# A change to a kernel

A Trainium2 kernel in raw Bass for eight cores. Each change is traced through the code before it is run; then its result is given, and at the end why.

## The inputs

The reference program's inputs, by name, type and shape, before any split over the cores:

~~~text
L0_attn_x: float32 [2, 4096, 2048]
L0_attn_w_dq: float32 [2048, 128]
L0_attn_gamma_q: float32 [128]
L0_attn_w_uq: float32 [128, 2048]
L0_attn_w_dkv: float32 [2048, 192]
L0_attn_gamma_kv: float32 [128]
L0_attn_w_ukv: float32 [128, 1280]
L0_attn_w_o: float32 [4096, 2048]
L0_ffn_w_up: float32 [4096, 2048]
L0_ffn_w_down: float32 [2048, 4096]
~~~

## The kernel

This version passes the check below. Parts that the changes do not touch are left out, as marked.

~~~python
import contextlib
import numpy as np
import ml_dtypes
import concourse.bass as bass
import concourse.mybir as mybir
from concourse.bass_utils import run_bass_kernel_spmd
F32 = mybir.dt.float32
BF16 = mybir.dt.bfloat16
I32 = mybir.dt.int32
AF = mybir.ActivationFunctionType
ALU = mybir.AluOpType
AX = mybir.AxisListType
BFD = ml_dtypes.bfloat16
B, S, D = 2, 4096, 2048
H, NKV = 16, 4
# ... lines 16 to 19 left out
EPS = 1e-5
CSC = float(1.0 / np.sqrt(128.0))
P = 128
NCH = 8
OWN = 8
IFF = 2 * D
NPC = 64
class Counts:
    def __init__(self, at=None):
        self.known = at
        self.at = {}
        self.n = {}
    def up(self, sem, *name, by=1):
        self.n[sem] = self.n.get(sem, 0) + by
        if name:
            self.at[(sem,) + name] = self.n[sem]
    def __call__(self, sem, *name):
        if self.known is None:
            return 1
        return self.known[(sem,) + name]
    def now(self, sem):
        return self.n.get(sem, 0)
# ... lines 42 to 45 left out
        self.n, self.tiles, self.diag, self.first, self.last = n, tiles, diag, first, last
        self.width = max(o + w for _, _, o, w in tiles)
def attention_pairs():
    pairs = []
    for i in range(OWN):
        for g in range(NKV):
# ... lines 52 to 54 left out
            for kt in range(0, 4 * i, 2):
                runs.append(([(kt, 0, 0, 512), (kt + 1, 0, 512, 512)], False))
            for r, (tiles, diag) in enumerate(runs):
                pairs.append(Pair(n, tiles, diag, r == 0, r == len(runs) - 1))
# ... lines 59 to 61 left out
UNIT_AT = {20 + 4 * u: u for u in range(64)}
SUM_AT = {}
for _k in range(48):
    _at = 20 + 16 * _k // 3
    while _at in SUM_AT or PAIRS[_at].diag:
        _at += 1
    SUM_AT[_at] = _k
STREAM = [("x", k) for k in range(32)]
# ... lines 70 to 80 stand in the diff
    LAND[_it] = 16 * _uses[_s]
RING_END = {s: [it for it in STREAM[:N5] if SLOT[it] == s][-1] for s in (3, 4)}
def build_program():
    first = Counts()
    _write(first)
    second = Counts(first.at)
    return _write(second)
def _write(c):
    nc = bass.Bass("TRN2", target_bir_lowering=False,
                   detect_race_conditions=False)
    def din(name, shape, dtype=F32):
        return nc.dram_tensor(name, list(shape), dtype,
                              kind="ExternalInput").ap()
    x_pc = din("x_pc", (32, P, D))
    x_own = din("x_own", (OWN * P, D))
# ... lines 96 to 101 left out
    w_pc = din("w_pc", (NPC, P, D))
# ... lines 103 to 106 left out
    ropeQ = din("ropeQ", (P, OWN * 64))
# ... lines 108 to 112 left out
    out_own = nc.dram_tensor("out_own", [OWN * P, D], F32,
                             kind="ExternalOutput").ap()
    x1_dram = nc.dram_tensor("x1_dram", [4 * P, D], F32,
                             kind="Internal").ap()
    top = contextlib.ExitStack()
    def sem(name):
        return top.enter_context(nc.semaphore(name))
    with top:
# ... lines 121 to 125 left out
        def at(name, cols, dtype, off, rows=P):
            return nc.alloc_sbuf_tensor_at(name, [rows, cols], dtype, offset=off)
        R_W = region(65536)
        R_Q = region(32768)
        R_Y = region(32768)
        R_R = region(24576)
        R_K = region(32768)
        R_I = region(16384)
        R_S = region(4096)
# ... lines 135 to 140 stand in the diff
        E = [at(f"e{i}", 1024, BF16, R_Y + 24576 + 2048 * i) for i in range(3)]
        wuvb = at("wuvb", 8 * CKV, BF16, R_Y + 24576 + 6144)
        o_ = R_W
        xT = [at(f"xT{i}", D, BF16, o_ + 4096 * i) for i in range(6)]
        wdkvb = at("wdkvb", 16 * 192, BF16, o_ + 24576)
        wdqb = at("wdqb", D, BF16, o_ + 30720)
        wuqb = at("wuqb", D, BF16, o_ + 34816)
        qtok = at("qtok", D, BF16, o_ + 38912)
        rkt = [at(f"rkt{i}", 512, F32, o_ + 43008 + 2048 * i) for i in range(2)]
        rqt = at("rqt", OWN * 64, F32, o_ + 47104)
# ... lines 151 to 166 left out
        ksq = at("ksq", D, BF16, R_I)
        qsq = at("qsq", D, BF16, R_I + 4096)
        wuqf = at("wuqf", D, F32, R_I + 8192)
        wuvf = at("wuvf", 8 * CKV, F32, R_S)
        Wp = [at(f"wp{h}", D, BF16, R_W + 4096 * h) for h in range(H)]
        wob = [at(f"wob{i}", D, BF16, R_I + 4096 * i) for i in range(4)]
        Ob = [at(f"ob{i}", 512, BF16, R_S + 1024 * i) for i in range(2)]
        dg = [at(f"dg{i}", 512, BF16, R_S + 2048 + 1024 * i) for i in range(2)]
        hb = [at(f"hb{q}", IFF, BF16, R_W + 8192 * q) for q in range(OWN)]
        y2 = [at(f"y2_{t}", D, F32, R_Y + 8192 * t) for t in range(4)]
        y2 += [at(f"y2_{t + 4}", D, F32, R_Q + 8192 * t) for t in range(4)]
        yt = [at(f"yt{i}", D, F32, R_K + 16384 + 8192 * i) for i in range(2)]
        y1 = y2[0:4] + [yt[t % 2] for t in range(4)]
# ... lines 180 to 186 stand in the diff
        iden = small("iden", P, BF16)
        onesb = small("onesb", P, BF16)
        onesf = small("onesf", P)
        maskb = small("maskb", 32, BF16)
        wsum = small("wsum", NPC)
        wt = small("wt", 4)
        bsA = small("bsA", 60)
        mvA = small("mvA", 20)
        km = small("km", 8)
        qm = small("qm", 8)
        kmx = small("kmx", 1)
        rt = small("rt", 8)
        ex = small("ex", 32)
# ... lines 200 to 206 stand in the diff
        mv1 = small("mv1", OWN * 2)
        bst = small("bst", OWN * 24)
        bst1 = bst
        assert end[0] <= nc.sbuf_usable_end, end[0] - nc.sbuf_usable_end
        ps = top.enter_context(nc.psum_tensor("ps", [P, 4096], F32))
        psb = ps.bitcast(BF16)
        def bank(b):
            return ps[:, b * 512:(b + 1) * 512]
        def bankb(b):
            return psb[:, b * 1024:(b + 1) * 1024]
# ... lines 217 to 223 stand in the diff
        out_stored = sem("out_stored")
        pe1, dve1, act1, pool1 = sem("pe_kv"), sem("dve_kv"), sem("act_kv"), sem("pool_kv")
        pe2, dve2, act2, pool2 = sem("pe_att"), sem("dve_att"), sem("act_att"), sem("pool_att")
        pe3, dve3, act3, pool3 = sem("pe_out"), sem("dve_out"), sem("act_out"), sem("pool_out")
        pe4_, dve4_, act4_, pool4_ = sem("ffn_pe"), sem("ffn_dve"), sem("ffn_act"), sem("ffn_pool")
        NCONST, NWTS = 12 * 16, 2 * 16
        def order(oc):
# ... lines 231 to 233 left out
            else:
                for half in range(2):
                    for q in range(OWN):
                        yield q, half
        T_AFTER_UP = {4: 0, 6: 1}
        T_AFTER_DOWN = {(0, 0): 2, (0, 1): 3, (2, 0): 4, (2, 1): 5, (4, 0): 6, (4, 1): 7}
        def consumed(e, item):
            kind, k = item
            if kind == "x":
                e.wait_ge(pool1, c("pool1", "x", k))
            elif kind == "wo":
                e.wait_ge(pool2, c("pool2", "wo", k))
            elif kind == "ws" and k < 48:
                e.wait_ge(dve2, c("dve2", "ws", k))
            elif kind == "ws":
                e.wait_ge(act3, c("act3", "ws", k))
            else:
                e.wait_ge(pool4_, c("pool", "wq", k))
        def landed(e, item):
            e.wait_ge(ring_landed[SLOT[item]], LAND[item])
        with nc.Block() as blk:
            @blk.sync
            def _(s):
                sources = {"x": x_pc, "wo": wo_pc, "ws": w_pc, "wf": w_pc}
                def piece(item):
                    if PRIOR[item]:
                        consumed(s, PRIOR[item])
                    s.dma_start(out=ring[SLOT[item]][:], in_=sources[item[0]][item[1]]
                                ).then_inc(ring_landed[SLOT[item]], 16)
                def residual(t):
                    s.dma_start(out=y1[t][:], in_=x_own[t * P:(t + 1) * P, :]).then_inc(xres_landed[t], 16)
                for item in STREAM[:N5]:
                    piece(item)
                consumed(s, RING_END[3])
# ... lines 268 to 302 stand in the diff
                s.wait_ge(out_stored, 16 * OWN)
            @blk.gpsimd
            def _(p):
                p.dma_start(out=wdkvb[:], in_=wdkv_t).then_inc(wts, 16)
                p.dma_start(out=wdqb[:], in_=wdq_t).then_inc(wts, 16)
                for n in range(32):
                    landed(p, ("x", n))
                    if n >= 4:
                        p.wait_ge(pe1, c("pe1", "x", n - 4))
                    src = ring[SLOT[("x", n)]]
# ... lines 313 to 320 left out
                for n in range(32):
# ... lines 322 to 324 left out
                    elif n == 0:
                        p.wait_ge(pe1, c("pe1", "qn", NCH - 1))
                    p.tensor_copy(wob[n % 4][:], ring[SLOT[("wo", n)]][:]).then_inc(pool2, 1)
                    c.up("pool2", "wo", n)
                def clip(n):
                    if n >= 8:
                        p.wait_ge(pe4_, c("pe", "w", n - 8))
                    elif n == 4:
                        p.wait_ge(dve3, c("dve3", "xint", 7))
                        p.wait_ge(spilled[2], 16)
                        p.wait_ge(spilled[3], 16)
                    p.wait_ge(dve4_, c("dve", "wint", n))
                    p.tensor_scalar(wq[n % 8][:], ringi[SLOT[("wf", n)]][:], 1.0, -1.0,
                                    op0=ALU.min, op1=ALU.max).then_inc(pool4_, 1)
                    c.up("pool", "wq", n)
                for t in range(OWN):
                    p.wait_ge(dve3, c("dve3", "xint", t))
                    p.wait_ge(pe3, c("pe3", "out", t, 3))
# ... lines 343 to 365 stand in the diff
                def main(r, k):
                    at0 = (r % 2) * 1024
                    if r == 0 and k == 0:
                        e.wait_ge(wts, NWTS)
                    if r >= 2 and k == 0:
                        e.wait_ge(dve1, c("dve1", "z", r - 2))
                    n = 4 * r + k
# ... lines 373 to 386 left out
                def turn(r):
# ... lines 388 to 393 left out
                    for j in range(4):
                        e.transpose(bankb(4)[:, j * P:(j + 1) * P], zt[:, (4 * r + j) * P:(4 * r + j + 1) * P], iden[:])
                        e.transpose(psb[64:128, 4 * 1024 + 512 + j * P:4 * 1024 + 512 + (j + 1) * P],
                                    krb[:, j * 64:(j + 1) * 64], iden[:])
                    e.transpose(bankb(7)[:, 0:P], cqb[:], iden[:]).then_inc(pe1, 1)
                    c.up("pe1", "T", r)
                def knope(r):
# ... lines 401 to 403 left out
                    e.matmul(bank(5), wukb[:, 0:128], zT[:], start=True, stop=True)
                    e.matmul(bank(6), wukb[:, 128:256], zT[:], start=True, stop=True).then_inc(pe1, 1)
                    c.up("pe1", "kn", r)
                def uq(r):
                    e.wait_ge(dve1, c("dve1", "cqT", r))
                    e.matmul(bank(7), cqT[:], wuqb[:, 1536:2048], start=True, stop=True)
                    e.wait_ge(act1, c("act1", "kn", r))
                    e.wait_ge(dve1, c("dve1", "kr", r))
                    for k in range(3):
                        i = e.matmul(bank(4 + k), cqT[:], wuqb[:, k * 512:(k + 1) * 512], start=True, stop=True)
                    i.then_inc(pe1, 1)
                    c.up("pe1", "uq", r)
                def knorm(r):
                    e.wait_ge(dve1, c("dve1", "qrope", r))
                    e.wait_ge(act1, c("act1", "ksq", r))
                    for g in range(NKV):
                        i = e.matmul(bank(7), selb[:, 3 - g:131 - g], ksq[:, g * 512:(g + 1) * 512], start=g == 0, stop=g == 3)
                    i.then_inc(pe1, 1)
                    c.up("pe1", "kn2", r)
                def qturn(r):
                    e.wait_ge(act1, c("act1", "uq", r, 2))
                    for h in range(H):
                        i = e.transpose(bankb(5 + h // 8)[:, h % 8 * P:(h % 8 + 1) * P], qtok[:, h * P:(h + 1) * P], iden[:])
                    i.then_inc(pe1, 1)
                    c.up("pe1", "qT", r)
                def qnorm(r):
                    e.wait_ge(act1, c("act1", "qsq", r))
                    for g in range(NKV):
                        i = e.matmul(bank(5), selb[:, 3 - g:131 - g], qsq[:, g * 512:(g + 1) * 512], start=g == 0, stop=g == 3)
# ... lines 433 to 451 left out
                e.matmul(bank(4)[:, 0:32], onesf[0:4, :], ex[0:4, :], start=True, stop=True).then_inc(pe1, 1)
# ... lines 453 to 493 left out
                def sums(n):
# ... lines 495 to 497 left out
                    for b in range(4):
                        i = e.matmul(bank(7)[:, b:b + 1], Ob[n % 2][0:1, b * P:(b + 1) * P], onesb[0:1, 0:1],
# ... lines 500 to 502 left out
                def spread(n):
                    e.wait_ge(dve2, c("dve2", "dg", n))
                    e.matmul(bank(7), onesb[:], dg[n % 2][:], start=True, stop=True).then_inc(pe2, 1)
# ... lines 506 to 526 left out
                def out(t, k):
                    if t:
                        e.wait_ge(dve3, c("dve3", "y", t - 1, k))
                    elif k == 0:
# ... lines 531 to 533 left out
                    for h in range(H):
                        i = e.matmul(bank(k), Q4[t][:, h * P:(h + 1) * P], Wp[h][:, k * 512:(k + 1) * 512],
# ... lines 536 to 538 left out
                def xturn(t):
                    e.wait_ge(pool3, c("pool3", "xq", t))
                    if t:
                        e.wait_ge(dve3, c("dve3", "xT", t - 1))
                        e.wait_ge(act3, c("act3", "xT", t - 1))
                    else:
                        e.wait_ge(dve3, c("dve3", "su"))
                    for half in range(2):
                        for b in range(8):
                            dc = half * 8 + b
                            i = e.transpose(bankb(6 + half)[:, b * P:(b + 1) * P], xqT[t][:, dc * P:(dc + 1) * P], iden[:])
                        i.then_inc(pe3, 1)
                        c.up("pe3", "xT", t, half)
                for t in range(OWN):
                    for k in range(4):
                        out(t, k)
                        if t == 0 and k == 0:
                            e.wait_ge(dve3, c("dve3", "wtu"))
                            e.matmul(bank(7)[:, 0:2], onesf[:], wt[:, 0:2], start=True, stop=True).then_inc(pe3, 1)
                            c.up("pe3", "su")
                        if k == 0 and t >= 2:
                            xturn(t - 2)
# ... lines 561 to 572 stand in the diff
                            e.wait_ge(act4_, c("act", "hT", q - 1, 3))
                        for b in range(8):
                            k = r * 8 + b
                            i = e.transpose(bankb(bnk)[:, b * P:(b + 1) * P], hb[q][:, k * P:(k + 1) * P], iden[:])
                        i.then_inc(pe4_, 1)
                        c.up("pe", "hT", q, r)
                def matmuls(q, act_of, chunk, start, stop, last, *name):
                    for k in range(16):
                        n = chunk * 4 + k // 4
                        if k % 4 == 0:
                            e.wait_ge(pool4_, c("pool", "wq", n))
                        i = e.matmul(bank(q), act_of(k), wq[n % 8][:, k % 4 * 512:(k % 4 + 1) * 512],
                                     start=start and k == 0, stop=stop and k == 15)
                        if last and k % 4 == 3 and k < 15:
                            i.then_inc(pe4_, 1)
                            c.up("pe", "w", n)
                    i.then_inc(pe4_, 1)
                    c.up("pe", *name)
                    if last:
# ... lines 592 to 598 stand in the diff
                        if q < 4:
                            e.wait_ge(dve3, c("dve3", "y", 7, q))
                        elif q == 6:
                            e.wait_ge(dve3, c("dve3", "xT", 7))
# ... lines 603 to 618 stand in the diff
                        if ic == 7 and q in T_AFTER_UP:
                            hturn(T_AFTER_UP[q])
                for oc in range(4):
                    for q, half in order(oc):
                        if half == 0 and oc:
                            e.wait_ge(dve4_, c("dve", "y", oc - 1, q))
                        elif half == 0:
                            e.wait_ge(act4_, c("act", "hT", q, 3))
                            e.wait_ge(dve4_, c("dve", "hT", q, 2))
                        matmuls(q, lambda k: hb[q][:, (half * 16 + k) * P:(half * 16 + k + 1) * P],
                                8 + oc * 2 + half, half == 0, half == 1, q == 7, "down", oc, q, half)
                        if oc == 0 and (q, half) in T_AFTER_DOWN:
                            hturn(T_AFTER_DOWN[(q, half)])
            @blk.vector
            def _(v):
# ... lines 634 to 636 left out
                def own1():
                    v.wait_ge(dve1, c.now("dve1"))
                v.wait_ge(consts, NCONST)
                done1(v.tensor_scalar(wukb[:], wukf[:], gkc[:], None, op0=ALU.mult))
                done1(v.tensor_scalar(wuqb[:], wuqf[:], gqc[:], None, op0=ALU.mult))
                w3 = ap3(wuvf, 0, [[1024, P], [P, 8], [1, P]])
                done1(v.tensor_tensor(w3, w3, ap3(gbc, 0, [[P, P], [0, 8], [1, P]]), op=ALU.mult))
# ... lines 644 to 646 left out
                done1(v.tensor_tensor(ap3(wuvb, 0, [[1024, P], [P, 8], [1, P]]), w3,
                                      ap3(gw0, 0, [[8, P], [1, 8], [0, P]]), op=ALU.subtract), "weights")
                def norm(r):
# ... lines 650 to 661 left out
                    done1(v.tensor_scalar(var, var, float(EPS), None, op0=ALU.add), "var", r)
                    rk = rkt[r % 2]
                    v.wait_ge(rk_landed[r % 2], 16 * (r // 2 + 1))
                    done1(v.tensor_tensor(ap3(kt1, 0, [[256, P], [128, 2], [64, 2], [1, 64]]),
                                          ap3(ps, at0 + P, [[4096, P], [512, 2], [192, 2], [1, 64]]),
                                          ap3(rk, 0, [[512, P], [128, 2], [64, 2], [1, 64]]), op=ALU.mult))
                    for odd in range(2):
                        done1(v.tensor_tensor(ap3(kt2, odd, [[256, P], [128, 2], [64, 2], [2, 32]]),
                                              ap3(ps, at0 + P + 1 - odd, [[4096, P], [512, 2], [192, 2], [2, 32]]),
                                              ap3(rk, 256 + odd, [[512, P], [128, 2], [64, 2], [2, 32]]), op=ALU.mult))
# ... lines 672 to 674 left out
                    done1(v.tensor_tensor(krb[:], kt1[:], kt2[:], op=ALU.add), "krope", r)
                    v.wait_ge(act1, c("act1", "rstd", r))
                    for k, o_ in enumerate(spots):
                        dst = zt[:, (4 * r + k) * P:(4 * r + k + 1) * P] if k < 4 else cqb[:]
                        done1(v.tensor_scalar(dst, ps[:, o_:o_ + P], mvA[:, 2 * k:2 * k + 1], mvA[:, 2 * k + 1:2 * k + 2],
                                              op0=ALU.subtract, op1=ALU.mult), *(("z", r) if k == 4 else ()))
# ... lines 681 to 749 left out
                def weigh(n):
# ... lines 751 to 754 left out
                    done2(v.reciprocal(r_, bank(7)[:, 0:4]))
                    v.wait_ge(dve2, c.now("dve2"))
                    if n >= 2:
                        v.wait_ge(pe2, c("pe2", "bc", n - 2))
                    done2(v.tensor_tensor(ap3(dg[n % 2], 0, [[512, P], [P, 4], [1, P]]),
                                          ap3(iden, 0, [[P, P], [0, 4], [1, P]]),
                                          ap3(rec, n % 2 * 4, [[8, P], [1, 4], [0, P]]), op=ALU.mult), "dg", n)
                def normed(n):
                    v.wait_ge(pe2, c("pe2", "bc", n))
                    v.wait_ge(dve2, c("dve2", "o", n))
                    done2(v.tensor_tensor(Q4[n // 4][:, n % 4 * 512:(n % 4 + 1) * 512], Ob[n % 2][:], bank(7), op=ALU.mult),
                          "ot", n)
                def wunit(u):
                    v.wait_ge(pe2, c("pe2", "wunit", u))
                    done2(v.tensor_copy(Wp[u // 4][:, u % 4 * 512:(u % 4 + 1) * 512], bank(6)), "wp", u)
                def wsums(k):
                    item = ("ws", k)
                    landed(v, item)
                    done2(v.tensor_reduce(wsum[:, k:k + 1], ring[SLOT[item]][:], axis=AX.X, op=ALU.add,
                                          apply_absolute_value=True), "ws", k)
# ... lines 775 to 790 left out
                def done3(ins, *name):
                    ins.then_inc(dve3, 1)
                    c.up("dve3", *name)
                def own3():
                    v.wait_ge(dve3, c.now("dve3"))
                def done(ins, *name):
                    ins.then_inc(dve4_, 1)
                    c.up("dve", *name)
                def scale(out, k, dn, own):
                    dn(v.tensor_scalar(sc[:, k:k + 1], out, float(EPS), None, op0=ALU.max))
                    own()
                    dn(v.reciprocal(sc[:, 16 + k:17 + k], sc[:, k:k + 1]))
                    own()
                def wint(n):
                    landed(v, ("wf", n))
                    s_ = SLOT[("wf", n)]
                    done(v.tensor_scalar(ringi[s_][:], ring[s_][:], (rsupv if n < 32 else rsdnv)[:], None, op0=ALU.mult),
                         "wint", n)
                def wmean(which, s, rs, dn, own, *name):
                    dn(v.tensor_scalar(s[:], bank(7)[:, 0:1], 1.0 / float(IFF * D), float(EPS), op0=ALU.mult, op1=ALU.max))
                    own()
                    dn(v.reciprocal(rs[:], s[:]), *name)
                    own()
                def xcopy(t):
                    v.wait_ge(pe3, c("pe3", "xT", t, 0))
# ... lines 816 to 821 stand in the diff
                    for k in range(4):
                        cols = y1[t][:, k * 512:(k + 1) * 512]
                        v.wait_ge(pe3, c("pe3", "out", t, k))
                        v.wait_ge(xres_landed[t], 16)
                        done3(v.tensor_tensor(cols, bank(k), cols, op=ALU.add), "y", t, k)
                        own3()
                        done3(v.bn_stats(bst1[:, t * 24 + k * 6:t * 24 + k * 6 + 6], cols))
                        if t == 0 and k == 1:
                            v.wait_ge(pe3, c("pe3", "su"))
                            wmean("su", supv, rsupv, done3, own3, "su")
                        if k == 1 and t >= 2:
                            xcopy(t - 2)
                    own3()
                    m_, r_ = mv1[:, 2 * t:2 * t + 1], mv1[:, 2 * t + 1:2 * t + 2]
                    done3(v.bn_aggr(mv1[:, 2 * t:2 * t + 2], bst1[:, t * 24:t * 24 + 24]))
                    own3()
                    done3(v.tensor_scalar(r_, r_, float(EPS), None, op0=ALU.add), "var", t)
                    v.wait_ge(act3, c("act3", "rstd", t))
                    done3(v.tensor_scalar(y1[t][:], y1[t][:], m_, r_, op0=ALU.subtract, op1=ALU.mult), "x1", t)
                    own3()
                    done3(v.tensor_reduce(sc[:, 32 + t:33 + t], y1[t][:], axis=AX.X, op=ALU.max, apply_absolute_value=True))
                    own3()
                    scale(sc[:, 32 + t:33 + t], t, done3, own3)
                    if t >= 2:
# ... lines 846 to 886 stand in the diff
                        v.wait_ge(res_landed[q - 4], 16)
                    cols = y2[q][:, oc * 512:(oc + 1) * 512]
# ... lines 889 to 915 stand in the diff
                            down(oc, q)
                        for n in wint_after.get((oc, q), ()):
                            wint(n)
                        if oc == 3:
                            own()
                            done(v.bn_aggr(mv[:, q * 2:q * 2 + 2], bst[:, q * 24:q * 24 + 24]))
                            own()
                            done(v.tensor_scalar(mv[:, q * 2 + 1:q * 2 + 2], mv[:, q * 2 + 1:q * 2 + 2], float(EPS), None,
                                                 op0=ALU.add), "mv", q)
                            v.wait_ge(act4_, c("act", "rstd", q))
                            own()
                            done(v.tensor_scalar(y2[q][:], y2[q][:], mv[:, q * 2:q * 2 + 1], mv[:, q * 2 + 1:q * 2 + 2],
                                                 op0=ALU.subtract, op1=ALU.mult), "out", q)
            @blk.scalar
            def _(a):
# ... lines 931 to 942 left out
                def rstd(r):
# ... lines 944 to 946 left out
                    a.wait_ge(act1, c.now("act1"))
                    done1(a.activation(var, var, AF.Exp, scale=-0.5), "rstd", r)
                def qcopy(r):
                    a.wait_ge(pe1, c("pe1", "qT", r))
                    done1(a.activation(Q4[r][:, 1024:2048], bankb(6), AF.Copy))
                    a.wait_ge(act1, c.now("act1"))
# ... lines 953 to 956 left out
                def keys(r):
                    a.wait_ge(pe1, c("pe1", "kn", r))
                    for odd in range(2):
                        done1(a.activation(ap3(Kf, r * D + odd * 512, [[NCH * D, 64], [1024, 2], [1, 512]]),
                                           ap3(ps, 5 * 512, [[4096, 64], [512, 2], [1, 512]], 64 * odd), AF.Copy),
                              *(("kn", r) if odd else ()))
                    a.wait_ge(act1, c.now("act1"))
# ... lines 964 to 967 left out
                def queries(r):
# ... lines 969 to 971 left out
                    for k in range(3):
                        done1(a.activation(ap3(qtok, 32 * k, [[D, P], [P, H], [1, 32]]),
                                           ap3(ps, (4 + k) * 512, [[4096, P], [32, H], [1, 32]]), AF.Copy), "uq", r, k)
# ... lines 975 to 988 left out
                a.wait_ge(act1, c.now("act1"))
                done1(a.activation(rt[0:4, :], rt[0:4, :], AF.Exp, scale=0.5), "root")
                a.wait_ge(dve1, c("dve1", "negB"))
                for k, p_ in enumerate(PAIRS):
# ... lines 993 to 996 left out
                    a.activation(E[k % 3][:, 0:p_.width], ps[:, at0:at0 + p_.width], AF.Exp, scale=CSC,
                                 bias=negB[:, p_.n:p_.n + 1]).then_inc(act2, 1)
                    c.up("act2", "exp", k)
                def done3(ins, *name):
                    ins.then_inc(act3, 1)
                    c.up("act3", *name)
                def wsums(k):
                    item = ("ws", k)
                    landed(a, item)
                    done3(a.activation(ring[SLOT[item]][:], ring[SLOT[item]][:], AF.Abs, accum_out=wsum[:, k:k + 1]), "ws", k)
# ... lines 1007 to 1013 stand in the diff
                    if t >= 2:
                        xcopy(t - 2)
                    r_ = mv1[:, 2 * t + 1:2 * t + 2]
                    a.wait_ge(dve3, c("dve3", "var", t))
                    done3(a.activation(r_, r_, AF.Ln))
                    a.wait_ge(act3, c.now("act3"))
                    done3(a.activation(r_, r_, AF.Exp, scale=-0.5), "rstd", t)
                    for k in rest.get(t, ()):
                        wsums(k)
                    if t >= 4:
                        a.wait_ge(dve3, c("dve3", "x1", t))
                        a.dma_start(out=x1_dram[(t - 4) * P:(t - 3) * P, :], in_=y1[t][:]).then_inc(spilled[t - 4], 16)
                xcopy(6)
                xcopy(7)
# ... lines 1028 to 1052 stand in the diff
                    done(a.activation(var, var, AF.Ln))
                    a.wait_ge(act4_, c.now("act"))
                    done(a.activation(var, var, AF.Exp, scale=-0.5), "rstd", q)
    return nc
def _own_rows(cc):
    return (512 * np.arange(OWN)[:, None] + 4 * np.arange(P)[None, :] + cc).reshape(-1)
def _host_inputs(inputs, core):
    s, cc = core // 4, core % 4
# ... lines 1061 to 1066 left out
    up = np.asarray(inputs["L0_ffn_w_up"], np.float32)
# ... lines 1068 to 1075 left out
    own = _own_rows(cc)
    cols = np.concatenate([96 * np.arange(H)[:, None] + 32 * k + np.arange(32)[None, :] for k in range(3)]
# ... lines 1078 to 1094 left out
    tq = np.stack([Cq[own], Sq[own]]).reshape(2, OWN, P, QR).transpose(2, 1, 0, 3).reshape(P, OWN * 64)
# ... lines 1096 to 1099 left out
    return {
        "x_pc": x_pc,
        "x_own": np.ascontiguousarray(xs[own]),
        "wdq_t": np.ascontiguousarray(w_dq.reshape(16, P, CQ).transpose(1, 0, 2).reshape(P, 16 * CQ)),
        "wdkv_t": np.ascontiguousarray(w_dkv.reshape(16, P, CKV + KR).transpose(1, 0, 2).reshape(P, 16 * (CKV + KR))),
        "wuq_p": np.ascontiguousarray(w_uq[:, cols]),
# ... lines 1106 to 1129 left out
~~~

## The check

Each version is built for the chip and then run in the instruction-level simulator with its race detector on. The run must end, and the outputs must be finite and agree with the reference within bounds. A version can fail by a data race, a semaphore race, a deadlock, NaN or inf, wrong values, a read of memory that it has not written, or a refusal by the build. The simulator fills memory that was never written with NaN and refuses most reads of bytes that still belong to an earlier tile.

## Change 1, to the kernel above

~~~diff
--- before.py
+++ after.py
@@ -70,11 +70,22 @@
 for k in range(16):
     STREAM += [("wo", 2 * k), ("ws", 3 * k), ("wo", 2 * k + 1), ("ws", 3 * k + 1), ("ws", 3 * k + 2)]
 N5 = len(STREAM)
-STREAM += [("ws", k) for k in range(48, 64)] + [("wf", k) for k in range(NPC)]
+for k in range(48, 64):
+    STREAM.append(("ws", k))
+    if k in (53, 56, 59, 62):
+        STREAM.append(("wf", (k - 53) // 3))
+STREAM += [("wf", k) for k in range(4, NPC)]
+N3 = STREAM.index(("wf", 7))
 SLOT, LAND, PRIOR = {}, {}, {}
-_uses, _user = [0] * 5, [None] * 5
+_uses, _user = [0] * 7, [None] * 7
+_last3 = [(p - N5) % 3 for p in range(N3 - 3, N3)]
 for _p, _it in enumerate(STREAM):
-    _s = _p % 5 if _p < N5 else (_p - N5) % 3
+    if _p < N5:
+        _s = _p % 5
+    elif _p < N3:
+        _s = (_p - N5) % 3
+    else:
+        _s = ([5, 6] + _last3)[(_p - N3) % 5]
     SLOT[_it], PRIOR[_it] = _s, _user[_s]
     _uses[_s] += 1
     _user[_s] = _it
@@ -135,6 +146,7 @@
         Q4 = [at(f"q4_{i}", D, BF16, R_Q + 4096 * i) for i in range(OWN)]
         ring = [at(f"ring{i}", D, F32, R_R + 8192 * i) for i in range(3)]
         ring += [at(f"ring{i + 3}", D, F32, R_Y + 8192 * i) for i in range(2)]
+        ring += [at(f"ring{i + 5}", D, F32, R_I + 8192 * i) for i in range(2)]
         ringi = [r.bitcast(I32) for r in ring]
         Kf = at("kf", NCH * D, BF16, R_K)
         zt = at("zt", S, BF16, R_Y + 16384)
@@ -180,7 +192,6 @@
         xqT = [at(f"xqT{t}", D, BF16, R_Q + 4096 * t) for t in range(OWN)]
         wq = [at(f"wq{i}", D, BF16, R_K + 4096 * i) for i in range(8)]
         ints = [at(f"ints{i}", D, I32, R_I + 8192 * i) for i in range(2)]
-        rl = [at(f"rl{i}", 512, F32, R_S + 2048 * i) for i in range(2)]
         def small(name, cols, dtype=F32):
             nbytes = cols * (2 if dtype == BF16 else 4)
             return at(name, cols, dtype, region((nbytes + 31) // 32 * 32))
@@ -200,7 +211,8 @@
         negB = small("negB", 32)
         rec = small("rec", 8)
         supv, rsupv, sdnv, rsdnv = small("supv", 1), small("rsupv", 1), small("sdnv", 1), small("rsdnv", 1)
-        srow1, srow2 = small("srow1", OWN), small("srow2", OWN)
+        sq1, sq127, srow2 = small("sq1", OWN), small("sq127", OWN), small("srow2", OWN)
+        up128, dn128 = small("up128", 1), small("dn128", 1)
         hm = small("hm", OWN * 8)
         sc = small("sc", 48)
         mv = small("mv", OWN * 2)
@@ -217,7 +229,7 @@
         consts = sem("consts_landed")
         wts = sem("weights_landed")
         rk_landed = [sem(f"rk_landed{i}") for i in range(2)]
-        ring_landed = [sem(f"ring_landed{i}") for i in range(5)]
+        ring_landed = [sem(f"ring_landed{i}") for i in range(7)]
         xres_landed = [sem(f"xres_landed{t}") for t in range(OWN)]
         spilled = [sem(f"x1_spilled{t}") for t in range(4)]
         res_landed = [sem(f"res_landed{t}") for t in range(4)]
@@ -268,35 +280,22 @@
                 consumed(s, RING_END[4])
                 residual(0)
                 residual(1)
-                for k in (48, 49):
-                    piece(("ws", k))
+                for item in STREAM[N5:N5 + 2]:
+                    piece(item)
                 s.wait_ge(pe2, c("pe2", "pv", len(PAIRS) - 1))
                 s.wait_ge(pe2, c("pe2", "wunit", 63))
                 residual(2)
                 residual(3)
-                for k in range(50, 54):
-                    piece(("ws", k))
+                for item in STREAM[N5 + 2:N5 + 6]:
+                    piece(item)
                 residual(4)
                 residual(5)
-                for k in range(54, 64):
-                    piece(("ws", k))
-                piece(("wf", 0))
-                piece(("wf", 1))
-                s.wait_ge(dve3, c("dve3", "xint", 4))
-                s.wait_ge(spilled[0], 16)
-                residual(6)
-                piece(("wf", 2))
-                s.wait_ge(dve3, c("dve3", "xint", 5))
-                s.wait_ge(spilled[1], 16)
-                residual(7)
-                for k in range(3, 39):
-                    piece(("wf", k))
-                s.wait_ge(pe4_, c("pe", "up", 7, 7))
-                for t in range(4):
-                    s.wait_ge(spilled[t], 16)
-                    s.dma_start(out=y2[4 + t][:], in_=x1_dram[t * P:(t + 1) * P, :]).then_inc(res_landed[t], 16)
-                for k in range(39, NPC):
-                    piece(("wf", k))
+                for item in STREAM[N5 + 6:]:
+                    if item == ("wf", 7):
+                        s.wait_ge(pool3, c("pool3", "xq", 6))
+                    elif item == ("wf", 8):
+                        s.wait_ge(pool3, c("pool3", "xq", 7))
+                    piece(item)
                 for t in range(OWN):
                     s.wait_ge(dve4_, c("dve", "out", t))
                     s.dma_start(out=out_own[t * P:(t + 1) * P, :], in_=y2[t][:]).then_inc(out_stored, 16)
@@ -343,23 +342,13 @@
                     p.tensor_scalar(xqT[t][:], ints[t % 2][:], 127.0, -127.0,
                                     op0=ALU.min, op1=ALU.max).then_inc(pool3, 1)
                     c.up("pool3", "xq", t)
-                    for n in {5: (0, 1), 6: (2,), 7: (3,)}.get(t, ()):
+                    for n in {2: (0,), 3: (1,), 4: (2,), 5: (3,)}.get(t, ()):
                         clip(n)
-                for n in range(4, 32):
-                    clip(n)
-                def hround(q):
-                    for half in range(2):
-                        p.wait_ge(dve4_, c("dve", "hint", q, half))
-                        p.tensor_scalar(hb[q][:, half * D:(half + 1) * D], ints[half][:], 127.0, -127.0,
-                                        op0=ALU.min, op1=ALU.max).then_inc(pool4_, 1)
-                        c.up("pool", "h", q, half)
-                for n in range(32, 35):
-                    clip(n)
-                for q in range(OWN):
-                    hround(q)
-                    for n in {0: (35,), 4: (36, 37, 38, 39)}.get(q, ()):
-                        clip(n)
-                for n in range(40, NPC):
+                    if t in (4, 5):
+                        p.wait_ge(spilled[t - 4], 16)
+                        p.dma_start(out=y1[t + 2][:], in_=x_own[(t + 2) * P:(t + 3) * P, :]
+                                    ).then_inc(xres_landed[t + 2], 16)
+                for n in range(4, NPC):
                     clip(n)
             @blk.tensor
             def _(e):
@@ -561,12 +550,15 @@
                 def hturn(q):
                     for r in range(4):
                         bnk = (q + r % 2) % 8
-                        e.wait_ge(pool4_, c("pool", "h", q, r // 2))
+                        if r < 2:
+                            e.wait_ge(dve4_, c("dve", "hround", q))
+                        else:
+                            e.wait_ge(act4_, c("act", "hround", q))
                         if r >= 2:
                             e.wait_ge(*((act4_, c("act", "hT", q, r - 2)) if r % 2 else (dve4_, c("dve", "hT", q, r - 2))))
                         elif r == 1:
                             if q < 7:
-                                e.wait_ge(act4_, c("act", "relu", 7, q + 1))
+                                e.wait_ge(dve4_, c("dve", "h", 7, q + 1))
                             else:
                                 e.wait_ge(dve4_, c("dve", "y", 0, 0))
                         elif q:
@@ -592,7 +584,7 @@
                         c.at[("pe", "w", n)] = c.now("pe")
                 def up(ic, q):
                     if ic:
-                        e.wait_ge(act4_, c("act", "relu", ic - 1, q))
+                        e.wait_ge(dve4_, c("dve", "h", ic - 1, q))
                     else:
                         e.wait_ge(dve3, c("dve3", "xT", q))
                         e.wait_ge(act3, c("act3", "xT", q))
@@ -603,16 +595,17 @@
                         elif q == 7:
                             e.wait_ge(dve4_, c("dve", "sd"))
                     matmuls(q, lambda k: xqT[q][:, k * P:(k + 1) * P], ic, True, True, q == 7, "up", ic, q)
-                xturn(6)
                 for q in range(OWN):
-                    if q == 4:
+                    up(0, q)
+                    if q == 0:
+                        xturn(6)
+                    if q == 3:
                         xturn(7)
-                    if q == 6:
+                    if q == 5:
                         e.wait_ge(dve3, c("dve3", "wtd"))
                         e.wait_ge(act3, c("act3", "xT", 7))
                         e.matmul(bank(7)[:, 0:2], onesf[:], wt[:, 2:4], start=True, stop=True).then_inc(pe4_, 1)
                         c.up("pe", "sd")
-                    up(0, q)
                 for ic in range(1, 8):
                     for q in range(OWN):
                         up(ic, q)
@@ -816,6 +809,8 @@
                     done3(v.tensor_copy(xqT[t][:, 0:1024], bankb(6)), "xT", t)
                 v.wait_ge(dve2, c.now("dve2"))
                 done3(v.memset(wt[:], 0.0))
+                done3(v.memset(up128[:], 128.0))
+                done3(v.memset(dn128[:], -128.0))
                 own3()
                 done3(v.tensor_reduce(wt[:, 0:1], wsum[:, 0:32], axis=AX.X, op=ALU.add), "wtu")
                 for t in range(OWN):
@@ -846,41 +841,44 @@
                         v.wait_ge(pool3, c("pool3", "xq", t - 2))
                     done3(v.tensor_scalar(ints[t % 2][:], y1[t][:], sc[:, 16 + t:17 + t], 127.0, op0=ALU.mult, op1=ALU.mult),
                           "xint", t)
-                    done3(v.tensor_scalar(srow1[:, t:t + 1], sc[:, t:t + 1], supv[:], 1.0 / 127.0, op0=ALU.mult, op1=ALU.mult),
-                          "xrow", t)
-                    for n in {5: (0, 1), 6: (2,), 7: (3,)}.get(t, ()):
+                    done3(v.tensor_scalar(sq1[:, t:t + 1], sc[:, t:t + 1], supv[:], 1.0 / 127.0, op0=ALU.mult, op1=ALU.mult))
+                    for n in {2: (0,), 3: (1,), 4: (2,), 5: (3,)}.get(t, ()):
                         wint(n)
-                xcopy(6)
+                own3()
+                done3(v.tensor_tensor(sq1[:], sq1[:], sq1[:], op=ALU.mult))
+                own3()
+                done3(v.tensor_scalar(sq127[:], sq1[:], 127.0, None, op0=ALU.mult))
                 v.wait_ge(act3, c("act3", "ws", 63))
                 done3(v.tensor_reduce(wt[:, 2:3], wsum[:, 32:64], axis=AX.X, op=ALU.add), "wtd")
-                xcopy(7)
-                v.wait_ge(pe4_, c("pe", "sd"))
-                wmean("sd", sdnv, rsdnv, done, lambda: v.wait_ge(dve4_, c.now("dve")), "sd")
+                own3()
                 def own():
                     v.wait_ge(dve4_, c.now("dve"))
                 def square(ic, q):
-                    k = ic * OWN + q
-                    v.wait_ge(act4_, c("act", "relu", ic, q))
+                    v.wait_ge(pe4_, c("pe", "up", ic, q))
                     cols = hb[q][:, ic * 512:(ic + 1) * 512]
-                    done(v.tensor_tensor(cols, rl[k % 2][:], rl[k % 2][:], op=ALU.mult), "h", ic, q)
+                    done(v.scalar_tensor_tensor(cols, bank(q), 0.0, bank(q), op0=ALU.max, op1=ALU.mult), "h", ic, q)
                     own()
                     done(v.tensor_reduce(hm[:, q * 8 + ic:q * 8 + ic + 1], cols, axis=AX.X, op=ALU.max))
                 def hround(q):
                     own()
                     done(v.tensor_reduce(sc[:, 40 + q:41 + q], hm[:, q * 8:q * 8 + 8], axis=AX.X, op=ALU.max))
                     own()
-                    scale(sc[:, 40 + q:41 + q], 8 + q, done, own)
+                    done(v.tensor_scalar(sc[:, 8 + q:9 + q], sc[:, 40 + q:41 + q], sq1[:, q:q + 1], float(EPS),
+                                         op0=ALU.mult, op1=ALU.max))
+                    own()
+                    done(v.reciprocal(sc[:, 24 + q:25 + q], sc[:, 8 + q:9 + q]))
+                    own()
+                    done(v.tensor_scalar(sc[:, 24 + q:25 + q], sc[:, 24 + q:25 + q], sq127[:, q:q + 1], None, op0=ALU.mult),
+                         "hscale", q)
                     done(v.tensor_scalar(srow2[:, q:q + 1], sc[:, 8 + q:9 + q], sdnv[:], 1.0 / 127.0, op0=ALU.mult, op1=ALU.mult))
                     own()
-                    for half in range(2):
-                        if q:
-                            v.wait_ge(pool4_, c("pool", "h", q - 1, half))
-                        done(v.tensor_scalar(ints[half][:], hb[q][:, half * D:(half + 1) * D], sc[:, 24 + q:25 + q], 127.0,
-                                             op0=ALU.mult, op1=ALU.mult), "hint", q, half)
+                    done(v.tensor_scalar(hb[q][:, 0:D], hb[q][:, 0:D], sc[:, 24 + q:25 + q], 128.0, op0=ALU.mult, op1=ALU.add),
+                         "hround", q)
                 def hcopy(q):
                     for r in (0, 2):
                         v.wait_ge(pe4_, c("pe", "hT", q, r))
-                        done(v.tensor_copy(hb[q][:, r * 1024:(r + 1) * 1024], bankb(q)), "hT", q, r)
+                        done(v.tensor_scalar(hb[q][:, r * 1024:(r + 1) * 1024], bankb(q), 128.0, None, op0=ALU.subtract),
+                             "hT", q, r)
                 def down(oc, q):
                     v.wait_ge(pe4_, c("pe", "down", oc, q, 1))
                     if oc == 0 and q >= 4:
@@ -889,27 +887,36 @@
                     done(v.scalar_tensor_tensor(cols, bank(q), srow2[:, q:q + 1], cols, op0=ALU.mult, op1=ALU.add), "y", oc, q)
                     own()
                     done(v.bn_stats(bst[:, q * 24 + oc * 6:q * 24 + oc * 6 + 6], cols))
+                wint_at = {(0, 0): (4, 5), (0, 1): (6,), (0, 2): (7,), (7, 2): (36, 37), (7, 4): (38, 39)}
+                for ic in range(1, 7):
+                    for k in range(4):
+                        wint_at[ic, 2 * k] = (4 * (ic + 1) + k,)
+                for k in range(4):
+                    wint_at[6, 2 * k + 1] = (32 + k,)
                 for ic in range(8):
                     for q in range(OWN):
-                        if ic == 7:
-                            for n in {0: (32, 33, 34), 1: (35,)}.get(q, ()):
-                                wint(n)
-                        elif q % 2 == 0:
-                            wint(4 * (ic + 1) + q // 2)
+                        for n in wint_at.get((ic, q), ()):
+                            wint(n)
                         square(ic, q)
-                        if ic == 7:
+                        if ic == 0 and q == 1:
+                            xcopy(6)
+                        elif ic == 0 and q == 3:
+                            xcopy(7)
+                        elif ic == 0 and q == 6:
+                            v.wait_ge(pe4_, c("pe", "sd"))
+                            wmean("sd", sdnv, rsdnv, done, own, "sd")
+                        elif ic == 7:
                             hround(q)
                             if q >= 2:
                                 hcopy(q - 2)
-                            for n in {3: (36, 37), 4: (38, 39)}.get(q, ()):
-                                wint(n)
                 down(0, 0)
                 hcopy(6)
                 down(0, 1)
                 hcopy(7)
-                wint_after = {(0, 5): (40, 41), (0, 6): (42, 43), (0, 7): (44, 45, 46, 47, 48, 49, 50),
-                              (1, 1): (51,), (1, 2): (52,), (1, 3): (53,), (1, 4): (54,), (1, 7): (55, 56, 57, 58),
-                              (2, 0): (59,), (2, 1): (60,), (2, 2): (61,), (2, 3): (62,), (2, 7): (63,)}
+                wint_after = {(0, 2): (40,), (0, 3): (41,), (0, 4): (42,), (0, 5): (43,), (0, 6): (44,),
+                              (0, 7): (45, 46, 47, 48, 49, 50, 51, 52),
+                              (1, 1): (53,), (1, 2): (54,), (1, 3): (55,), (1, 4): (56,), (1, 7): (57, 58, 59, 60),
+                              (2, 1): (61,), (2, 2): (62,), (2, 3): (63,)}
                 for oc in range(4):
                     for q in range(OWN):
                         if oc or q >= 2:
@@ -1007,7 +1014,7 @@
                 def xcopy(t):
                     a.wait_ge(pe3, c("pe3", "xT", t, 1))
                     done3(a.activation(xqT[t][:, 1024:2048], bankb(7), AF.Copy), "xT", t)
-                rest = {-1: (48, 49), 0: (50, 51, 52), 1: (53, 54, 55), 2: (56, 57, 58), 3: (59, 60, 61), 4: (62, 63)}
+                rest = {-1: (48, 49), 0: (50, 51, 52), 1: (53, 54), 2: (55,), 3: (56, 57), 4: (58, 59), 5: (60, 61, 62), 6: (63,)}
                 for k in rest[-1]:
                     wsums(k)
                 for t in range(OWN):
@@ -1028,25 +1035,27 @@
                 def done(ins, *name):
                     ins.then_inc(act4_, 1)
                     c.up("act", *name)
-                def relu(ic, q):
-                    k = ic * OWN + q
-                    a.wait_ge(pe4_, c("pe", "up", ic, q))
-                    if k >= 2:
-                        a.wait_ge(dve4_, c("dve", "h", (k - 2) // OWN, (k - 2) % OWN))
-                    if k < OWN:
-                        a.wait_ge(dve3, c("dve3", "xrow", q))
-                    done(a.activation(rl[k % 2][:], bank(q), AF.Relu, scale=srow1[:, q:q + 1]), "relu", ic, q)
+                def hround(q):
+                    a.wait_ge(dve4_, c("dve", "hscale", q))
+                    done(a.activation(hb[q][:, D:IFF], hb[q][:, D:IFF], AF.Relu, scale=sc[:, 24 + q:25 + q], bias=up128[:]),
+                         "hround", q)
                 def hcopy(q):
                     for r in (1, 3):
                         a.wait_ge(pe4_, c("pe", "hT", q, r))
-                        done(a.activation(hb[q][:, r * 1024:(r + 1) * 1024], bankb((q + 1) % 8), AF.Copy), "hT", q, r)
-                for ic in range(8):
-                    for q in range(OWN):
-                        relu(ic, q)
-                        if ic == 7 and q in T_AFTER_UP:
-                            hcopy(T_AFTER_UP[q])
-                for q in range(2, 8):
-                    hcopy(q)
+                        done(a.activation(hb[q][:, r * 1024:(r + 1) * 1024], bankb((q + 1) % 8), AF.Relu, bias=dn128[:]),
+                             "hT", q, r)
+                def reload(t):
+                    a.wait_ge(pe4_, c("pe", "up", 7, 2 * t + 1))
+                    a.wait_ge(spilled[t], 16)
+                    a.dma_start(out=y2[4 + t][:], in_=x1_dram[t * P:(t + 1) * P, :]).then_inc(res_landed[t], 16)
+                for q in range(OWN):
+                    hround(q)
+                    if q >= 2:
+                        hcopy(q - 2)
+                        if q < 6:
+                            reload(q - 2)
+                hcopy(6)
+                hcopy(7)
                 for q in range(OWN):
                     var = mv[:, q * 2 + 1:q * 2 + 2]
                     a.wait_ge(dve4_, c("dve", "mv", q))
~~~

### Trace

1. Inventory, in diff order.
 - STREAM interleaves wf0-3 among ws48-63. From wf7 (N3), slots rotate over [5, 6] plus the last three.
 - Ring tiles 5 and 6 at R_I, R_I+8192. `rl` is removed. `sq1`, `sq127`, `up128`, `dn128` are added. `ring_landed` grows to 7.
 - Sync: residual(6), residual(7) and the x1 reloads leave, and waits on xq 6 and xq 7 come before wf7 and wf8.
 - Pool: clips 0-3 at t=2..5, two x_own DMAs, `hround` gone.
 - PE: `hturn` and `up` waits change. xturn(6) moves inside up(0,·).
 - Vector: constants, `sq1`, PSUM-reading `square`, new `hround`, `hcopy` subtracting 128, new wint schedule.
 - Scalar: new `rest`, `hround`, `hcopy` with bias, `reload`.

2. Stream slots. Positions after N5: ws48-53 = 0-5, wf0 = 6, ws54-56 = 7-9, wf1 = 10, ws57-59 = 11-13, wf2 = 14, ws60-62 = 15-17, wf3 = 18, ws63 = 19, wf4-6 = 20-22, wf7 = 23. `STREAM[N5 + 2:N5 + 6]` is still ws50-53. wf7 takes slot 5, wf8 slot 6, and wf9-11 reuse positions 20-22 oldest first. Each later wf n has PRIOR wf n-5. LAND follows the same table.

3. Does the interleaving deadlock? wf0's PRIOR is ws51 (ACT, t=0), and wint(0) is at t=2. ws56 (slot 0) waits for clip(0), which Pool does at t=2, and ACT wants ws56 at t=3. wf2 waits for ws57 (ACT t=3), and DVE wants it at t=4. wf3 waits for ws60, which ACT takes at t=5 after "rstd" 5; DVE has issued "var" 5 before its wint(3). ws62, ahead of wf3, waits for clip(2) at Pool's t=4. Every producer comes earlier, so no cycle.

4. Ring 5 and 6 overlie `ints`. ints[0]'s last reader is xq 6 and ints[1]'s is xq 7. The lines `s.wait_ge(pool3, c("pool3", "xq", 6))` and the one for 7 precede wf7 and wf8. The removed `hround` was the only later user of `ints`. Closed.

5. residual(6) and residual(7) on Pool. y1[6] is yt[0], last used by t=4. Pool waited for xint 4 before xq 4, and `p.wait_ge(spilled[t - 4], 16)` covers the spill's read. DVE's t=6 waits for xres_landed[6], and Pool reaches that DMA without needing t=6. The wq 4-7 bytes over yt remain guarded by clip(4)'s waits on xint 7, spilled[2] and spilled[3].

6. PE start of the FFN. up(0,0) needs wq 0-3, clipped by t=5. xturn(6) fills banks 6 and 7, and DVE's xcopy(6) follows square(0,1), whose up(0,1) is behind xturn(6) without needing its result. xturn(7) after up(0,3) waits for the t=6 copies. "sd" into bank 7 waits for ACT's xT 7. up(0,6) waits for DVE's xT 7, and up(0,7) for "sd", which DVE produces after square(0,6). This order runs.

7. wint schedule. wint(13) at (2,2) needs wf13, PRIOR wf8; clip(8) waits for w 0 from up(0,7). wint(37) at (7,2) needs clip(32), which waits for w 24 of up(6,7). wint(45) after down(0,7) needs clip(40) and w 32. wint(53) at (1,1) needs clip(48) and w 40, in chunk 10, the first half for oc 1. The printed branch of `order` takes half 0 for all q first; its condition is left out, so this count rests on oc 1 taking that branch. wint(63) needs clip(58), w 50, also chunk 12. No cycle appears.

8. End of up. DVE's hcopy(0) at (7,2) needs hturn(0), which follows up(7,4); that needs only h(6,4). hturn(0) r=1 writes bank 1 after `c("dve", "h", 7, q + 1)`. hcopy(2) at (7,4) needs hturn(2) after down(0,0) half 0, whose weights 32-35 were prepared in ic 6. hturn(3) after half 1 needs wint 38 and 39, issued at (7,4) earlier. hturn(6) r=1 waits for h(7,7), before DVE's hcopy(6). Runs.

9. Rounding. sc[24+q] becomes 127·sq1/max(hmax·sq1, EPS), so the product plus 128 lies in 128..255, where bf16 spacing is 1. The bf16 output therefore rounds to integers, and `hcopy` removes 128. ACT's Relu changes nothing on non-negative values. DVE takes columns 0:D, read by r 0 and 1; ACT takes D:IFF, read by r 2 and 3; the `hturn` waits match. `sq1` and `sq127` are covered by the `own3()` after "wtd", and `up128` by ACT's wait on "hscale".

10. Reload. y2[4+t] overlies xqT[2t] and xqT[2t+1]. The wait on up(7, 2t+1) plus in-order matmuls covers both readers, and `spilled[t]` covers the DRAM source. Closed.

11. `square`, operand by operand: `v.scalar_tensor_tensor(cols, bank(q), 0.0, bank(q), op0=ALU.max, op1=ALU.mult)`. in0 is 512 fp32 of PSUM bank q, the scalar is an immediate, and in1 is the same PSUM bank. Is that legal? The Trainium skill's PSUM page says a Vector instruction may take at most one tensor input from PSUM; given two, the chip reads the second as zeros and raises no error. The listed exceptions are pointer scalars and two match pairs; this is neither. The old code had ACT put Relu into `rl` in SBUF and squared that. Other printed Vector ops on PSUM, such as `normed` (`Ob`, bank(7)) and `down` (bank(q), `cols`), pair PSUM with SBUF.

12. Consequence. This instruction runs 64 times, on every up tile. If it is refused, the build stops. If it is accepted with the measured behaviour, max(x,0)·0 = 0 for all h, hm is 0, EPS keeps the reciprocal finite, and the whole FFN contribution vanishes: wrong values. Whether the build enforces the rule is not stated by the skill page, which reports only the silicon result.

13. Space: the new small tiles add about 100 bytes and the ring tiles reuse R_I. Nothing there.

14. Weighing. Ordering, slots and arithmetic close. The two-PSUM operand is certain on every schedule, and a build check meets it before any value exists. The forecast is a refusal at build for an operand the hardware rules do not allow, with wrong values as the alternative if the builder lets it through.

Verdict before the run: the build refuses it (chance of passing: 17 in 100).

### Result

The version was refused by the build.

~~~text
AssertionError: scalar_tensor_tensor: in0 and in1 cannot both be in PSUM; an instruction reads at most one non-scalar input from PSUM (copy one to SBUF first)
  line 96, in build_program: _write(first)
  line 625, in _write: @blk.vector
  line 900, in _: square(ic, q)
  line 859, in square: done(v.scalar_tensor_tensor(cols, bank(q), 0.0, bank(q), op0=ALU.max, op1=ALU.mult), "h", ic, q)
~~~

## Trying a fix

Step 11 found this fault: the AssertionError names `scalar_tensor_tensor` in `square(ic, q)`, where in0 and in1 are both `bank(q)`. The repair needs one fp32 SBUF intermediate; R_S still has `rl`'s place, and a Vector max keeps ReLU off ACT. `down` and `normed` already pair PSUM with SBUF.

~~~diff
--- before.py
+++ after.py
@@ -193,4 +193,5 @@
         wq = [at(f"wq{i}", D, BF16, R_K + 4096 * i) for i in range(8)]
         ints = [at(f"ints{i}", D, I32, R_I + 8192 * i) for i in range(2)]
+        rl = at("rl", 512, F32, R_S)
         def small(name, cols, dtype=F32):
             nbytes = cols * (2 if dtype == BF16 else 4)
@@ -857,5 +858,7 @@
                     v.wait_ge(pe4_, c("pe", "up", ic, q))
                     cols = hb[q][:, ic * 512:(ic + 1) * 512]
-                    done(v.scalar_tensor_tensor(cols, bank(q), 0.0, bank(q), op0=ALU.max, op1=ALU.mult), "h", ic, q)
+                    done(v.tensor_scalar(rl[:], bank(q), 0.0, None, op0=ALU.max))
+                    own()
+                    done(v.tensor_tensor(cols, rl[:], rl[:], op=ALU.mult), "h", ic, q)
                     own()
                     done(v.tensor_reduce(hm[:, q * 8 + ic:q * 8 + ic + 1], cols, axis=AX.X, op=ALU.max))
~~~

The max has one PSUM input and the multiply reads only SBUF, so the assertion is met. `own()` orders the write of `rl` before its reads, and the `own()` after the multiply orders reuse, so one buffer suffices. "h" still follows the bank's read. R_S is reused, so the space total stays. The main risk is a hidden fault later in the vector or scalar block, which the build had not reached; the ordering steps make that less likely. Chance of passing: 80 in 100.

The patched version passed the check.

The pass confirms that `square` with one PSUM input builds and that its values, waits and reuse of `rl` hold in this check; the patched version was not run on a chip. The patch cures the fault for the check and keeps the rectify and square on the Vector engine. It gives up the single fused instruction: each of the 64 tiles gains one Vector instruction and an `own()`. No other printed place needs mending.

## Why change 1 failed

What decides the case is the limit of one non-scalar PSUM input per instruction. The build enforces it, and the Trainium skill's page on PSUM gives it for VectorE. Before the change, ScalarE's `relu` read the bank and left its result in `rl`, so `square` had only SBUF inputs. The change deleted both. The build stopped in its first pass, so that run tested no wait or slot order.

On a chip. The build refuses this version, so no program exists and nothing reaches a chip.

The trace in hindsight. Step 11 decided it, and step 14 rightly put a build check ahead of any value. Step 8 is false in "that needs only h(6,4)": up(7,4) also waits for wq 28 to 31 inside `matmuls`. Their wints are issued in ic 6 (4·7 + k), so its conclusion is unaffected. Steps 2, 5 and 10 hold as recounted, wf7 at position 23 included. The small tiles of step 13 add a net 96 bytes per partition: four of 32 added, `srow1`'s 32 removed.

Step 7 rests partly on the left-out condition of `order`. Step 12 left open whether the build enforces the rule; the message settles that it does, and its wrong-values alternative was not run. The refused version did not test the ordering of steps 3 to 8. The patched version kept the change's schedule and passed, which agrees with their conclusion that it runs.

To carry over. When a change fuses a PSUM evacuation into a two-tensor Vector instruction, check the memory of in0 and in1 separately: at most one may be PSUM, even when both name the same bank.
